# A change to a kernel

A Trainium2 kernel in Tile for eight cores. Each change is traced through the code before it is run; then its result is given, and at the end why.

## The inputs

From the reference program:

~~~python
kernel_name = 'mk_cond_seq_d1_seqx_r4_ce6ba9'
~~~

The reference program's inputs, by name, type and shape, before any split over the cores:

~~~text
x: bfloat16 [8, 256, 256]
cond_1024: bfloat16 [8, 256]
L0_cond_w_qkv: bfloat16 [256, 768]
L0_cond_b_qkv: bfloat16 [768]
L0_cond_w_proj: bfloat16 [256, 256]
L0_cond_b_proj: bfloat16 [256]
L0_cond_w_ada: bfloat16 [256, 1536]
L0_cond_b_ada: bfloat16 [1536]
L0_cond_w1: bfloat16 [256, 1024]
L0_cond_b1: bfloat16 [1024]
L0_cond_w2: bfloat16 [1024, 256]
L0_cond_b2: bfloat16 [256]
~~~

## The kernel

This version passes the check below.

~~~python
from contextlib import ExitStack
import concourse.bass as bass
from concourse import mybir
from concourse.kernels.custom_comms.operand import get_peer_info
from concourse.libnrt import PhysicalAddress
from concourse.masks import make_identity
F32 = mybir.dt.float32
BF16 = mybir.dt.bfloat16
ALU = mybir.AluOpType
ACT = mybir.ActivationFunctionType
AX = mybir.AxisListType
def input_shard_spec():
    return {
        "x": (("core_a", "core_b", "hbm"), None, None),
        "cond_1024": (("core_a", "core_b", "hbm"), None),
    }
def kernel(tc, ins, outs):
    nc = tc.nc
    x = ins["x"]
    cond = ins["cond_1024"]
    w_qkv, b_qkv = ins["L0_cond_w_qkv"], ins["L0_cond_b_qkv"]
    w_proj, b_proj = ins["L0_cond_w_proj"], ins["L0_cond_b_proj"]
    w_ada, b_ada = ins["L0_cond_w_ada"], ins["L0_cond_b_ada"]
    w1, b1 = ins["L0_cond_w1"], ins["L0_cond_b1"]
    w2, b2 = ins["L0_cond_w2"], ins["L0_cond_b2"]
    out = outs[0]
    EPS = 1e-6
    C, H, D, FF = 256, 16, 16, 1024
    mm = nc.tensor.matmul
    with (
        tc.sbuf_pool(name="const", bufs=1) as cp,
        tc.sbuf_pool(name="work", bufs=1) as wp,
        tc.sbuf_pool(name="pt", bufs=8) as ptp,
        tc.psum_pool(name="ps_s", bufs=3) as psS,
        tc.psum_pool(name="ps_m", bufs=1) as psM,
        tc.manual_schedule(),
        ExitStack() as stack,
    ):
        xt = cp.tile([128, 2, C], BF16, name="xt")
        ct = cp.tile([128, 2], BF16, name="ct")
        wa = [cp.tile([128, 2, n], BF16, name=f"wa{i}") for i, n in enumerate((512, 256, 512, 256))]
        wa_off = (0, 512, 768, 1280)
        wq = cp.tile([128, 2, 768], BF16, name="wq")
        wpr = cp.tile([128, 2, C], BF16, name="wpr")
        w1t = cp.tile([128, 2, FF], BF16, name="w1t")
        w2t = cp.tile([128, 8, C], BF16, name="w2t")
        ba = cp.tile([128, 128], BF16, name="ba")
        bq = cp.tile([128, 128], BF16, name="bq")
        b1t = cp.tile([128, 128], BF16, name="b1t")
        bp = cp.tile([128, C], BF16, name="bp")
        b2t = cp.tile([128, C], BF16, name="b2t")
        ones = cp.tile([128, 128], BF16, name="ones")
        zer = cp.tile([128, 512], BF16, name="zer")
        ident = cp.tile([128, 128], BF16, name="ident")
        mhalf = cp.tile([128, 2], F32, name="mhalf")
        pmask = cp.tile([128, 2], F32, name="pmask")
        vaug = wp.tile([128, 2, H, D + 1], BF16, name="vaug")
        st = [wp.tile([128, 9], F32, name=f"st{i}") for i in range(4)]
        tp0 = psS.tile([128, 2, 512], F32, name="tp0", tag="s")
        k0 = psS.tile([128, 2, 512], F32, name="k0", tag="s")
        tp1 = psS.tile([128, 2, 512], F32, name="tp1", tag="s")
        pm = [psM.tile([128, 512], F32, name=f"pm{i}") for i in range(2)]
        wada_v = w_ada.rearrange("(p j) n -> p j n", j=2)
        def load_wa(i):
            nc.sync.dma_start(out=wa[i][:], in_=wada_v[:, :, wa_off[i] : wa_off[i] + wa[i].shape[2]])
        def row(ap):
            return ap.rearrange("(o n) -> o n", o=1)
        def rows(ap):
            return ap.rearrange("(c p) -> c p", p=128)
        def pick(c, n=128):
            return ident[:, c : c + 1].broadcast_to([128, n])
        res = [wp.tile([128, C], BF16, name=f"resb{j}") for j in range(2)]
        every = [wp.tile([128, 8, C], BF16, name=f"every{j}") for j in range(2)]
        out_v = out.rearrange("b (p j) c -> p j b c", j=2)
        BODY = (mybir.EngineType.PE, mybir.EngineType.Activation, mybir.EngineType.DVE, mybir.EngineType.Pool)
        ENGINES = (mybir.EngineType.Pool, mybir.EngineType.SP)
        NARM = 256
        def send(j):
            for arm in tc.SwitchCoreId(ENGINES, n=NARM):
                rank = arm.logical % 8
                chip = [PhysicalAddress(arm.pa.node_id, arm.pa.rid, pnc) for pnc in range(8)]
                root = next(pa for pa in chip if pa.to_logical() % 8 == 0)
                masks = {pa.to_logical() % 8: get_peer_info(pa, root).peer_dma_mask for pa in chip}
                if j == 0 and rank == 0:
                    coll.wait_entry_barrier(synchronizes=[])
                if rank == 0:
                    nc.sync.dma_start(out=out_v[:, j, 0, :], in_=res[j][:])
                    coll.wait_inc(coll.sems[j], sum(masks[r].bit_count() for r in range(1, 8)), acquire=[every[j][:, 1:, :]])
                    nc.sync.dma_start(out=out_v[:, j, 1:, :], in_=every[j][:, 1:, :])
                else:
                    coll.remote_dma(
                        every[j][:, rank, :],
                        res[j][:],
                        remote_sem=coll.sems[j],
                        pid=root.pnc,
                        routing_id=root.rid,
                        dma_engine_mask=masks[rank],
                    )
        nc.vector.memzero(bq[:])
        nc.vector.memzero(ba[:])
        nc.sync.dma_start(out=xt[:], in_=x[0].rearrange("(p j) c -> p j c", j=2))
        nc.scalar.dma_start(out=ct[:], in_=cond[0].rearrange("(p j) -> p j", j=2))
        load_wa(0)
        nc.sync.dma_start(out=wq[:], in_=w_qkv.rearrange("(k p) n -> p k n", p=128))
        nc.vector.memzero(zer[:])
        nc.gpsimd.dma_start(out=ba[0:12, :], in_=rows(b_ada))
        nc.gpsimd.dma_start(out=bq[0:6, :], in_=rows(b_qkv))
        make_identity(nc, ident[:])
        nc.vector.memset(mhalf[:], -0.5)
        for i in range(4):
            nc.vector.memset(st[i][:, 6:8], 0.0)
            nc.vector.memset(st[i][:, 8:9], C * EPS)
        nc.vector.memset(ones[:], 1.0)
        nc.vector.memzero(bp[:])
        nc.vector.memzero(b1t[:])
        nc.vector.memset(vaug[:, :, :, D : D + 1], 1.0)
        for i in (2, 1, 3):
            load_wa(i)
        nc.sync.dma_start(out=wpr[:], in_=w_proj.rearrange("(k p) n -> p k n", p=128))
        nc.sync.dma_start(out=bp[0:1, :], in_=row(b_proj))
        nc.sync.dma_start(out=w2t[:], in_=w2.rearrange("(k p) n -> p k n", p=128))
        nc.sync.dma_start(out=b1t[0:8, :], in_=rows(b1))
        nc.sync.dma_start(out=w1t[:], in_=w1.rearrange("(k p) n -> p k n", p=128))
        def dummy(n, ps):
            for _ in range(n):
                mm(ps, zer[:, 0:128], zer[:, 0 : ps.shape[1]], start=True, stop=True)
        dummy(20, pm[1][:, 0:144])
        touched = {}
        def bank(tile, b, inst):
            for o in touched.get((tile, 1 - b), ()):
                if o.ins.engine == inst.ins.engine:
                    continue
                tc.declare_no_dep(inst.ins, o.ins, reason="other PSUM bank of the tile")
            touched.setdefault((tile, b), []).append(inst)
            return inst
        coll = stack.enter_context(tc.collective(replica_groups=[list(range(8))], shared_outs=[every[0][:], every[1][:]], sems=2))
        en = wp.tile([128, 2], F32, name="en")
        sc = wp.tile([128, 2], BF16, name="sc")
        mv1 = wp.tile([128, 2, 2], F32, name="mv1")
        rs1 = wp.tile([128, 2], F32, name="rs1")
        xc = wp.tile([128, 2, C], BF16, name="xc")
        nc.scalar.activation(en[:], ct[:], ACT.Exp, scale=-1.0)
        for j in range(2):
            nc.vector.bn_stats(st[j][:, 0:6], xt[:, j, :])
            if j == 0:
                nc.vector.tensor_scalar(en[:], en[:], 1.0, None, ALU.add)
            else:
                nc.vector.reciprocal(en[:], en[:])
            nc.vector.bn_aggr(mv1[:, j, :], st[j][:])
            nc.gpsimd.tensor_tensor(rs1[:, j : j + 1], mv1[:, j, 1:2], mhalf[:, 0:1], ALU.pow)
        nc.gpsimd.dma_start(out=b2t[:], in_=row(b2).broadcast_to([128, C]))
        nc.vector.tensor_tensor(sc[:], ct[:], en[:], ALU.mult)
        for j in range(2):
            nc.vector.tensor_scalar(xc[:, j, :], xt[:, j, :], mv1[:, j, 0:1], None, ALU.subtract)
        idv = ident[:].rearrange("p (s e d) -> p s e d", s=4, e=2)
        def mod_mm(i, c0, ps, main):
            if not main:
                mm(ps, ba[:], ident[:, c0 : c0 + 4], start=True, stop=False, skip_group_check=True)
                return
            for col in range(4):
                for j in range(2):
                    mm(ps[:, col : col + 1], wa[i][:, j, col * 128 : (col + 1) * 128], sc[:, j : j + 1], start=False, stop=(j == 1), skip_group_check=True)
        def mod_evac(ps, name):
            m = wp.tile([128, 4], F32, name=name)
            nc.vector.tensor_copy(m[:, 0:2], ps[:, 0:2])
            nc.vector.tensor_scalar(m[:, 2:4], ps[:, 2:4], 1.0, None, ALU.add)
            return m
        def gate_mm(i, c0, ps, first):
            for b in range(2):
                mm(ps[:, b * 128 : (b + 1) * 128], pick(c0 + b), ba[:], start=(first and b == 0), stop=False, skip_group_check=True)
            for j in range(2):
                mm(ps, sc[:, j : j + 1].broadcast_to([128, 128]), wa[i][:, j, :], start=False, stop=(j == 1), skip_group_check=True)
        q0 = [pm[0][:, 0:128], tp1[:, 0, 128:256]]
        k1, q1 = pm[1][:, 0:256], pm[1][:, 256:512]
        def acc(ps, lhs, rhs, stop):
            return mm(ps, lhs, rhs, start=False, stop=stop, skip_group_check=True)
        def preset(ps, t, n, start):
            return mm(ps, bq[:], pick(t, n), start=start, stop=False, skip_group_check=True)
        mod_mm(0, 0, pm[1][:, 0:4], False)
        dummy(4, tp1[:, 0, 0:144])
        mod_mm(0, 0, pm[1][:, 0:4], True)
        for kc in range(2):
            bank("k0", kc, preset(k0[:, kc, 0:128], 2, 128, True))
        preset(q0[0], 0, 128, True)
        diag = wp.tile([128, 2, 128], BF16, name="diag")
        hT = wp.tile([128, 2, 256], BF16, name="hT")
        for j, tp in enumerate((tp0, tp1)):
            if j == 1:
                mod1 = mod_evac(pm[1][:, 0:4], "mod1")
            nc.vector.tensor_scalar(diag[:, j, :], ident[:], rs1[:, j : j + 1], None, ALU.mult)
            for cc in range(2):
                bank(f"tp{j}", cc, mm(tp[:, cc, 0:128], xc[:, j, cc * 128 : (cc + 1) * 128], diag[:, j, :], start=True, stop=True))
        for e in range(2):
            nc.vector.tensor_reduce(pmask[:, e : e + 1], idv[:, :, e, :], AX.XY, ALU.add)
        for j, tp in enumerate((tp0, tp1)):
            js = slice(j * 128, (j + 1) * 128)
            bank(f"tp{j}", 0, nc.vector.tensor_scalar(hT[:, 0, js], tp[:, 0, 0:128], mod1[:, 2:3], mod1[:, 0:1], ALU.mult, ALU.add))
            bank(f"tp{j}", 1, nc.scalar.activation(hT[:, 1, js], tp[:, 1, 0:128], ACT.Identity, bias=mod1[:, 1:2], scale=mod1[:, 3:4]))
        preset(k1, 3, 256, True)
        preset(q1, 1, 256, False)
        qT = wp.tile([128, 2, 256], BF16, name="qT")
        kTm = wp.tile([128, 2, 2, 256], BF16, name="kTm")
        def w_k(t, k):
            return wq[:, k, 256 + t * 128 : 384 + t * 128]
        def w_q(t, k):
            return wq[:, k, t * 128 : (t + 1) * 128]
        for j in range(2):
            js = slice(j * 128, (j + 1) * 128)
            if j == 1:
                bank("tp1", 0, preset(q0[1], 0, 128, True))
            for k in range(2):
                bank("k0", j, acc(k0[:, j, 0:128], w_k(0, k), hT[:, k, js], k == 1))
            for k in range(2):
                m = acc(q0[j], w_q(0, k), hT[:, k, js], k == 1)
                if j == 1:
                    bank("tp1", 0, m)
        for k in range(2):
            acc(k1, w_k(1, k), hT[:, k, :], k == 1)
        for k in range(2):
            acc(q1, w_q(1, k), hT[:, k, :], k == 1)
        def k_evac(out, ps, n):
            return nc.vector.tensor_tensor(out, ps.unsqueeze(1).broadcast_to([128, 2, n]), pmask[:].unsqueeze(2).broadcast_to([128, 2, n]), ALU.mult)
        bank("k0", 0, k_evac(kTm[:, 0, :, 0:128], k0[:, 0, 0:128], 128))
        nc.scalar.copy(qT[:, 0, 0:128], q0[0])
        bank("k0", 1, k_evac(kTm[:, 0, :, 128:256], k0[:, 1, 0:128], 128))
        bank("tp1", 0, nc.vector.tensor_copy(qT[:, 0, 128:256], q0[1]))
        pts = {}
        def scores(j, t):
            ss = [psS.tile([128, 2, 2, 2, 128], F32, name="s", tag="s") for _ in range(2)]
            for kc in range(2):
                for e in range(2):
                    for a in range(4):
                        lo = 32 * a
                        mm(
                            ss[a // 2][:, a % 2, e, kc, :],
                            kTm[lo : lo + 32, t, e, kc * 128 : (kc + 1) * 128],
                            qT[lo : lo + 32, t, j * 128 : (j + 1) * 128],
                            start=True,
                            stop=True,
                            tile_position=(lo, 0),
                        )
            for half in range(2):
                pt = ptp.tile([128, 2, 2, 2, 128], BF16, name="pt")
                if (j, t, half) == (1, 1, 1):
                    for a in range(2):
                        nc.scalar.activation(pt[:, a], ss[half][:, a], ACT.Exp, scale=0.25)
                else:
                    nc.scalar.activation(pt[:], ss[half][:], ACT.Exp, scale=0.25)
                pts[(j, t, half)] = pt
        rz = wp.tile([128, 2, 2, 8, 1], F32, name="rz")
        attn = [wp.tile([128, 2, 8, D], BF16, name=f"attn{j}") for j in range(2)]
        attnT = [wp.tile([128, 2, 128], BF16, name=f"attnT{j}") for j in range(2)]
        def av_slot(j, t):
            return pm[max(j, t)][:, 0:136].rearrange("p (h d) -> p h d", h=8)
        def values(j, t, half):
            av = av_slot(j, t)
            pt = pts[(j, t, half)]
            for a in range(2):
                for e in range(2):
                    hh = 2 * (2 * half + a) + e
                    for kc in range(2):
                        mm(av[:, hh, :], pt[:, a, e, kc, :], vaug[:, kc, 8 * t + hh, :], start=(kc == 0), stop=(kc == 1))
        def recip(j, t):
            av = av_slot(j, t)
            nc.vector.reciprocal(rz[:, j, t], av[:, :, D : D + 1])
        def scale_av(j, t):
            av = av_slot(j, t)
            nc.vector.tensor_tensor(attn[j][:, t, :, :], av[:, :, 0:D], rz[:, j, t].broadcast_to([128, 8, D]), ALU.mult)
        def normalize(j, t):
            recip(j, t)
            scale_av(j, t)
        def attn_T(j, t, slot, in_bank=lambda i: i):
            tpa = slot.bitcast(BF16)
            in_bank(nc.tensor.transpose(tpa, attn[j][:, t, :, :].rearrange("p h d -> p (h d)"), ident[:]))
            nc.vector.tensor_copy(attnT[j][:, t, :], tpa)
        hT2 = [wp.tile([128, 2, 128], BF16, name=f"hT2{j}") for j in range(2)]
        ge = [wp.tile([128, 8, 128], BF16, name=f"ge{j}") for j in range(2)]
        diag2 = wp.tile([128, 2, 128], BF16, name="diag2")
        xc2 = wp.tile([128, 2, C], BF16, name="xc2")
        hps = {}
        def hp_alloc(j):
            hps[j] = psS.tile([128, 8, 128], F32, name="hp", tag="s")
        def mlp1_bias(j, hf):
            cs = slice(4 * hf, 4 * hf + 4)
            pk = ident[:, cs].unsqueeze(2).broadcast_to([128, 4, 128])
            return bank(f"hp{j}", hf, mm(hps[j][:, cs, :], b1t[:], pk, start=True, stop=False, skip_group_check=True))
        def mlp1(j, lo, hi, ks=(0, 1), last=True):
            for k in ks:
                for c in range(lo, hi):
                    bank(f"hp{j}", c // 4, mm(hps[j][:, c, :], w1t[:, k, c * 128 : (c + 1) * 128], hT2[j][:, k, :], start=False, stop=(last and k == ks[-1]), skip_group_check=True))
        def mlp2(j, r, lo, hi):
            for c in range(lo, hi):
                i = mm(r, ge[j][:, c, :], w2g[:, c, :], start=False, stop=(c == 7), skip_group_check=True)
                if j == 1:
                    bank("fin", 0, i)
        def store(j, r):
            return nc.vector.tensor_tensor(res[j][:], r, b2g[:], ALU.add)
        def quarter(p):
            if p == 2:
                return "pm1", 0, pm[1][:, 256:512].rearrange("p (c q) -> p c q", c=2)
            j, b = (1, p) if p < 2 else (0, 1)
            return f"hp{j}", b, hps[j][:, 4 * b : 4 * b + 2, :]
        def mlp1_bias_q(p):
            key, b, ps = quarter(p)
            pk = ident[:, 2 * p : 2 * p + 2].unsqueeze(2).broadcast_to([128, 2, 128])
            bank(key, b, mm(ps, b1t[:], pk, start=True, stop=False, skip_group_check=True))
        def mlp1_q(p):
            key, b, ps = quarter(p)
            for k in range(2):
                for i in range(2):
                    c = 2 * p + i
                    bank(key, b, mm(ps[:, i, :], w1t[:, k, c * 128 : (c + 1) * 128], hT2[1][:, k, :], start=False, stop=(k == 1), skip_group_check=True))
        def gelu_q(p):
            key, b, ps = quarter(p)
            bank(key, b, nc.scalar.activation(ge[1][:, 2 * p : 2 * p + 2, :], ps, ACT.Gelu_apprx_tanh))
        def gelu(j, hf):
            bank(f"hp{j}", hf, nc.scalar.activation(ge[j][:, 4 * hf : 4 * hf + 4, :], hps[j][:, 4 * hf : 4 * hf + 4, :], ACT.Gelu_apprx_tanh))
        g12 = wp.tile([128, 2, C], F32, name="g12")
        g1, g2 = g12[:, 0, :], g12[:, 1, :]
        wpg = wp.tile([128, 2, C], BF16, name="wpg")
        bpg = wp.tile([128, C], BF16, name="bpg")
        w2g = wp.tile([128, 8, C], BF16, name="w2g")
        b2g = wp.tile([128, C], BF16, name="b2g")
        scores(0, 0)
        k_evac(kTm[:, 1], k1, 256)
        nc.vector.tensor_copy(qT[:, 1, :], q1)
        vps = pm[0][:].rearrange("p (k b n) -> p k b n", k=2, b=2)
        for b in range(2):
            mm(vps[:, :, b, :], pick(4 + b), bq[:].unsqueeze(1).broadcast_to([128, 2, 128]), start=(b == 0), stop=False, skip_group_check=True)
        for kc in range(2):
            for k in range(2):
                mm(pm[0][:, kc * 256 : (kc + 1) * 256], hT[:, k, kc * 128 : (kc + 1) * 128], wq[:, k, 512:768], start=False, stop=(k == 1), skip_group_check=True)
        nc.vector.tensor_copy(vaug[:, :, :, 0:D], pm[0][:].rearrange("p (k h d) -> p k h d", k=2, h=H))
        gate_mm(1, 4, pm[1][:, 0:256], True)
        nc.vector.tensor_copy(g1, pm[1][:, 0:256])
        nc.vector.tensor_tensor(bpg[:], bp[:], g1, ALU.mult)
        scores(0, 1)
        dummy(2, pm[0][:])
        gate_mm(3, 10, pm[1][:, 256:512], True)
        nc.vector.tensor_copy(g2, pm[1][:, 256:512])
        nc.vector.tensor_tensor(b2g[:], b2t[:], g2, ALU.mult)
        g1b, g2b = (g.unsqueeze(1).broadcast_to([128, 2, C]) for g in (g1, g2))
        def fold_w2(eng, q):
            eng.tensor_tensor(w2g[:, 2 * q : 2 * q + 2, :], w2t[:, 2 * q : 2 * q + 2, :], g2b, ALU.mult)
        nc.gpsimd.tensor_tensor(wpg[:], wpr[:], g1b, ALU.mult)
        for q in range(3):
            fold_w2(nc.gpsimd, q)
        mod_mm(2, 6, pm[0][:, 480:484], False)
        mod_mm(2, 6, pm[0][:, 480:484], True)
        values(0, 0, 0)
        values(0, 0, 1)
        normalize(0, 0)
        mod2 = mod_evac(pm[0][:, 480:484], "mod2")
        scores(1, 0)
        values(0, 1, 0)
        values(0, 1, 1)
        normalize(0, 1)
        dummy(1, pm[0][:])
        attn_T(0, 0, pm[0][:, 192:256])
        r0 = pm[0][:, 256:512]
        def residual(r, j, in_bank=lambda i: i):
            in_bank(mm(r, ident[:], xt[:, j, :], start=True, stop=False, skip_group_check=True))
            in_bank(mm(r, ones[:], bpg[:], start=False, stop=False, skip_group_check=True))
        def proj(r, j, t, in_bank=lambda i: i):
            in_bank(mm(r, attnT[j][:, t, :], wpg[:, t, :], start=False, stop=(t == 1), skip_group_check=True))
        def in_fin(b):
            return lambda i: bank("fin", b, i)
        attn_T(0, 1, pm[1][:, 192:256])
        scores(1, 1)
        residual(r0, 0)
        proj(r0, 0, 0)
        proj(r0, 0, 1)
        ls_mv = [wp.tile([128, 2], F32, name=f"ls{j}_mv") for j in range(2)]
        ls_rs = [wp.tile([128, 1], F32, name=f"ls{j}_rs") for j in range(2)]
        def stats(j, r):
            return nc.vector.bn_stats(st[2 + j][:, 0:6], r)
        def mean_var(j):
            nc.vector.bn_aggr(ls_mv[j][:], st[2 + j][:])
        def rstd(j):
            nc.gpsimd.tensor_tensor(ls_rs[j][:], ls_mv[j][:, 1:2], mhalf[:, 0:1], ALU.pow)
        def center(j, r):
            return nc.vector.tensor_scalar(xc2[:, j, :], r, ls_mv[j][:, 0:1], None, ALU.subtract)
        def diag_std(j):
            nc.vector.tensor_scalar(diag2[:, j, :], ident[:], ls_rs[j][:], None, ALU.mult)
        def ln2_T(j, cc, ps):
            return mm(ps, xc2[:, j, cc * 128 : (cc + 1) * 128], diag2[:, j, :], start=True, stop=True)
        def hT2_dve(j, src):
            return nc.vector.tensor_scalar(hT2[j][:, 0, :], src, mod2[:, 2:3], mod2[:, 0:1], ALU.mult, ALU.add)
        def hT2_act(j, src):
            return nc.scalar.activation(hT2[j][:, 1, :], src, ACT.Identity, bias=mod2[:, 1:2], scale=mod2[:, 3:4])
        values(1, 0, 0)
        values(1, 0, 1)
        stats(0, r0)
        recip(1, 0)
        mean_var(0)
        rstd(0)
        scale_av(1, 0)
        center(0, r0)
        fin = psS.tile([128, 2, 512], F32, name="fin", tag="s")
        r1 = fin[:, 0, 0:256]
        residual(r1, 1, in_fin(0))
        hp_alloc(0)
        mlp1_bias(0, 0)
        mlp1_bias(0, 1)
        gwarm = wp.tile([128, 1], BF16, name="gwarm")
        nc.scalar.activation(gwarm[:], mhalf[:, 0:1], ACT.Gelu_apprx_tanh)
        attn_T(1, 0, fin[:, 1, 384:448], in_fin(1))
        diag_std(0)
        values(1, 1, 0)
        tq0 = [fin[:, 1, 0:128], fin[:, 1, 128:256]]
        values(1, 1, 1)
        for cc in range(2):
            in_fin(1)(ln2_T(0, cc, tq0[cc]))
        hp_alloc(1)
        mlp1_bias_q(0)
        recip(1, 1)
        scale_av(1, 1)
        in_fin(1)(hT2_dve(0, tq0[0]))
        in_fin(1)(hT2_act(0, tq0[1]))
        proj(r1, 1, 0, in_fin(0))
        mlp1_bias_q(1)
        rzf = rz[:].rearrange("p j t h o -> p (j t h o)")
        bad = wp.tile([128, 2, 32], BF16, name="bad")
        nbad = wp.tile([1, 1], mybir.dt.int32, name="nbad")
        nc.gpsimd.tensor_scalar(bad[:, 0, :], rzf, 2.0**-80, None, ALU.is_lt)
        nc.gpsimd.tensor_scalar(bad[:, 1, :], rzf, 2.0**40, None, ALU.is_gt)
        fold_w2(nc.gpsimd, 3)
        attn_T(1, 1, pm[1][:, 192:256])
        mlp1(0, 0, 4, (0,), False)
        nb = pm[1][:, 0:64]
        mm(nb, ones[:], bad[:].rearrange("p b h -> p (b h)"), start=True, stop=True)
        nc.vector.tensor_reduce(nbad[:], nb[0:1, :], AX.X, ALU.max)
        proj(r1, 1, 1, in_fin(0))
        mlp1(0, 0, 4, (1,))
        gelu(0, 0)
        mlp1(0, 4, 8)
        mlp1_bias_q(2)
        def safe_attention():
            sm = wp.tile([128, 4, 256], F32, name="sm")
            pb = wp.tile([128, 4, 256], BF16, name="pb")
            pT = wp.tile([128, 8, 128], BF16, name="pT")
            mx = wp.tile([128, 4], F32, name="mx")
            sc4 = hps[0][:].rearrange("p (h x) q -> p h (x q)", h=4)
            for j in range(2):
                for t in range(2):
                    for half in range(2):
                        for a in range(2):
                            lo = 32 * (2 * half + a)
                            for e in range(2):
                                mm(
                                    sc4[:, 2 * a + e, :],
                                    qT[lo : lo + 32, t, j * 128 : (j + 1) * 128],
                                    kTm[lo : lo + 32, t, e, :],
                                    start=True,
                                    stop=True,
                                    tile_position=(lo, 0),
                                )
                        nc.vector.tensor_reduce(mx[:], sc4, AX.X, ALU.max)
                        nc.vector.tensor_tensor(sm[:], sc4, mx[:].unsqueeze(2).broadcast_to([128, 4, 256]), ALU.subtract)
                        nc.scalar.activation(pb[:], sm[:], ACT.Exp, scale=0.25)
                        tpp = hps[0][:, 0:4, :].rearrange("p c q -> p (c q)").bitcast(BF16).rearrange("p (h q) -> p h q", h=8)
                        for h in range(4):
                            for kc in range(2):
                                nc.tensor.transpose(tpp[:, 2 * h + kc, :], pb[:, h, kc * 128 : (kc + 1) * 128], ident[:])
                        nc.vector.tensor_copy(pT[:], tpp)
                        av = hps[0][:, 4, 0:68].rearrange("p (h d) -> p h d", h=4)
                        for h in range(4):
                            for kc in range(2):
                                mm(av[:, h, :], pT[:, 2 * h + kc, :], vaug[:, kc, 8 * t + 4 * half + h, :], start=(kc == 0), stop=(kc == 1))
                        rq = rz[:, j, t, 4 * half : 4 * half + 4, :]
                        nc.vector.reciprocal(rq, av[:, :, D : D + 1])
                        nc.vector.tensor_tensor(attn[j][:, t, 4 * half : 4 * half + 4, :], av[:, :, 0:D], rq.broadcast_to([128, 4, D]), ALU.mult)
                    attn_T(j, t, hps[0][:, 5, 0:64])
            for j, r in enumerate((r0, r1)):
                residual(r, j)
                for t in range(2):
                    proj(r, j, t)
                stats(j, r)
                mean_var(j)
                rstd(j)
                center(j, r)
            diag_std(0)
            tq = [hps[0][:, 0, :], hps[0][:, 4, :]]
            for cc in range(2):
                ln2_T(0, cc, tq[cc])
            hT2_dve(0, tq[0])
            hT2_act(0, tq[1])
            for hf in range(2):
                mlp1_bias(0, hf)
                mlp1(0, 4 * hf, 4 * hf + 4)
            gelu(0, 0)
        in_fin(0)(stats(1, r1))
        mean_var(1)
        rstd(1)
        in_fin(0)(center(1, r1))
        unsafe = nc.values_load(nbad[:], engines=BODY, min_val=0, max_val=128, skip_runtime_bounds_check_because="a sum of 128 zeros and ones")
        with tc.If(unsafe != 0, preferred_fallthrough_block=False, label="unsafe"):
            safe_attention()
        diag_std(1)
        tq1 = [hps[0][:, 0, :], fin[:, 1, 0:128]]
        gelu(0, 1)
        mlp2(0, r0, 0, 3)
        bank("hp0", 0, ln2_T(1, 0, tq1[0]))
        ln2_T(1, 1, tq1[1])
        hT2_dve(1, tq1[0])
        hT2_act(1, tq1[1])
        mlp2(0, r0, 3, 8)
        mlp1_bias_q(3)
        store(0, r0)
        send(0)
        for p in range(4):
            mlp1_q(p)
            gelu_q(p)
        for p in range(4):
            mlp2(1, r1, 2 * p, 2 * p + 2)
        in_fin(0)(store(1, r1))
        send(1)
~~~

## The check

Each version is built for the chip and then run in the instruction-level simulator with its race detector on. The run must end, and the outputs must be finite and agree with the reference within bounds. A version can fail by a data race, a semaphore race, a deadlock, NaN or inf, wrong values, a read of memory that it has not written, or a refusal by the build. The simulator fills memory that was never written with NaN and refuses most reads of bytes that still belong to an earlier tile. Tile gives a tile its slot at its first write; tiles of one tag take their slots in the order in which the code first writes them, while other ready work may be reordered; a deadlock over slots is found when the kernel is built.

## Change 1, to the kernel above

~~~diff
--- before.py
+++ after.py
@@ -140,6 +140,9 @@
         rs1 = wp.tile([128, 2], F32, name="rs1")
         xc = wp.tile([128, 2, C], BF16, name="xc")
         nc.scalar.activation(en[:], ct[:], ACT.Exp, scale=-1.0)
+        lane = wp.tile([128, 2], F32, name="lane")
+        nc.gpsimd.iota(lane[:], [[D, 2]], base=0, channel_multiplier=1, allow_small_or_imprecise_dtypes=True)
+        nc.gpsimd.tensor_scalar(pmask[:], lane[:], 2.0 * D, float(D), ALU.mod, ALU.is_lt)
         for j in range(2):
             nc.vector.bn_stats(st[j][:, 0:6], xt[:, j, :])
             if j == 0:
@@ -152,7 +155,6 @@
         nc.vector.tensor_tensor(sc[:], ct[:], en[:], ALU.mult)
         for j in range(2):
             nc.vector.tensor_scalar(xc[:, j, :], xt[:, j, :], mv1[:, j, 0:1], None, ALU.subtract)
-        idv = ident[:].rearrange("p (s e d) -> p s e d", s=4, e=2)
         def mod_mm(i, c0, ps, main):
             if not main:
                 mm(ps, ba[:], ident[:, c0 : c0 + 4], start=True, stop=False, skip_group_check=True)
@@ -181,7 +183,6 @@
         mod_mm(0, 0, pm[1][:, 0:4], True)
         for kc in range(2):
             bank("k0", kc, preset(k0[:, kc, 0:128], 2, 128, True))
-        preset(q0[0], 0, 128, True)
         diag = wp.tile([128, 2, 128], BF16, name="diag")
         hT = wp.tile([128, 2, 256], BF16, name="hT")
         for j, tp in enumerate((tp0, tp1)):
@@ -190,14 +191,13 @@
             nc.vector.tensor_scalar(diag[:, j, :], ident[:], rs1[:, j : j + 1], None, ALU.mult)
             for cc in range(2):
                 bank(f"tp{j}", cc, mm(tp[:, cc, 0:128], xc[:, j, cc * 128 : (cc + 1) * 128], diag[:, j, :], start=True, stop=True))
-        for e in range(2):
-            nc.vector.tensor_reduce(pmask[:, e : e + 1], idv[:, :, e, :], AX.XY, ALU.add)
+            if j == 0:
+                preset(q0[0], 0, 128, True)
         for j, tp in enumerate((tp0, tp1)):
             js = slice(j * 128, (j + 1) * 128)
             bank(f"tp{j}", 0, nc.vector.tensor_scalar(hT[:, 0, js], tp[:, 0, 0:128], mod1[:, 2:3], mod1[:, 0:1], ALU.mult, ALU.add))
             bank(f"tp{j}", 1, nc.scalar.activation(hT[:, 1, js], tp[:, 1, 0:128], ACT.Identity, bias=mod1[:, 1:2], scale=mod1[:, 3:4]))
         preset(k1, 3, 256, True)
-        preset(q1, 1, 256, False)
         qT = wp.tile([128, 2, 256], BF16, name="qT")
         kTm = wp.tile([128, 2, 2, 256], BF16, name="kTm")
         def w_k(t, k):
@@ -216,8 +216,6 @@
                     bank("tp1", 0, m)
         for k in range(2):
             acc(k1, w_k(1, k), hT[:, k, :], k == 1)
-        for k in range(2):
-            acc(q1, w_q(1, k), hT[:, k, :], k == 1)
         def k_evac(out, ps, n):
             return nc.vector.tensor_tensor(out, ps.unsqueeze(1).broadcast_to([128, 2, n]), pmask[:].unsqueeze(2).broadcast_to([128, 2, n]), ALU.mult)
         bank("k0", 0, k_evac(kTm[:, 0, :, 0:128], k0[:, 0, 0:128], 128))
@@ -322,6 +320,9 @@
         w2g = wp.tile([128, 8, C], BF16, name="w2g")
         b2g = wp.tile([128, C], BF16, name="b2g")
         scores(0, 0)
+        preset(q1, 1, 256, False)
+        for k in range(2):
+            acc(q1, w_q(1, k), hT[:, k, :], k == 1)
         k_evac(kTm[:, 1], k1, 256)
         nc.vector.tensor_copy(qT[:, 1, :], q1)
         vps = pm[0][:].rearrange("p (k b n) -> p k b n", k=2, b=2)
~~~

### Trace

1. Hunks in order.
 - Hunk 1 adds the SBUF tile `lane` [128,2] F32 (pool `wp`), a Pool `iota` into it, and a Pool `tensor_scalar` writing `pmask`.
 - Hunk 2 drops the view `idv`.
 - Hunk 3 removes `preset(q0[0], 0, 128, True)` from its place after the k0 presets.
 - Hunk 4 removes the two DVE reduces into `pmask` and puts `preset(q0[0], ...)` after the j == 0 transposes. Its bank is pm[0].
 - Hunk 5 removes `preset(q1, 1, 256, False)` after k1's preset; the bank is pm[1], columns 256:512.
 - Hunk 6 removes q1's two accumulating matmuls.
 - Hunk 7 puts q1's preset and matmuls after `scores(0, 0)`.

2. Is the new mask the old one? The old view split column c into s, e, d with sizes 4, 2, 16, so `pmask[p,e]` was 1 exactly when (p // 16) % 2 == e. The iota pattern `[[D, 2]]`, base 0, multiplier 1 gives lane[p,e] = p + 16e, taken mod 32 and compared with 16.
 - p = 0: values 0, 16 give 1, 0.
 - p = 15: 15, 31 give 1, 0.
 - p = 16: 16, 32→0 give 0, 1.
 - p = 69: 69→5, 85→21 give 1, 0.
 - p = 127: 127→31, 143→15 give 0, 1.
 All agree, and the largest value, 143, is exact in fp32.

3. Are the operands legal? Both new instructions touch only SBUF, and the Trainium skill's GPSIMD page names `iota` as work for that engine. Input and output of the `tensor_scalar` are F32 [128,2], and its two scalars and two ops follow the argument order of `hT`'s `ALU.mult, ALU.add`. The `mod` op on Pool is the least supported point: the Trainium skill does not say whether Pool takes it. Nothing printed shows a refusal, so this remains a small residual risk. `lane` adds 8 data bytes per partition, so no space sum is needed.

4. Who writes `lane` and `pmask` before the reads? The iota writes all 256 elements of `lane`. The Pool pair is adjacent, and issue order alone does not order all Q7 cores, but each core reads the same 16 partitions it wrote, and Tile records the RAW on `lane` besides. `pmask[:]` is fully written, and its first reader is `k_evac(kTm[:, 0, :, 0:128], ...)`, much later in the code, on DVE. That is a tracked cross-engine RAW. The next Pool neighbour is the `pow` into rs1, which depends on neither. `idv` has no remaining use.

5. Does moving q0[0]'s preset lose data or bits? The earlier writes are to pm[1], tp1 and k0; none is to pm[0]. The preset has start=True, bank pm[0], and its first accumulation is `acc(q0[j], w_q(0, k), ...)` at j = 0, after the whole loop. It therefore still precedes, and no other group is open in pm[0]. Its input `bq` was zeroed and loaded at the start. Closed. The tag "s" tiles keep their first-write order, since q0[0] lies in pm[0].

6. Can q1 accumulate onto stale bits? pm[1] first gets `dummy` on 0:144 and mod_mm on 0:4, then `preset(k1, 3, 256, True)`, whose start clears the bits of the whole bank and sets 0:256. The k1 accumulations touch 0:256 only. Scores write "s" tiles. When q1's preset (start=False) arrives, bits of 256:512 are clear, so it overwrites with the bias; k = 0 and k = 1 then add. No start occurs in pm[1] between. k1's finished data stays untouched, so the values are the same.

7. Does `k_evac(kTm[:, 1], k1, 256)` collide with q1's PE writes in the same bank? q1's matmuls now stand just before it. Neither goes through `bank()`, so no declared exemption covers them; Tile's same-bank tracking makes DVE wait. The later `gate_mm(1, 4, pm[1][:, 0:256], True)` clears bits after both DVE reads, again tracked.

8. Could scores(0,0) ahead of q1 deadlock? It needs kTm[:,0] and qT[:,0], from k0, q0[0] and q0[1], not q1. Its two tiles take slots from tp0, k0 and tp1, released after hT's reads, k0's `k_evac`s and the qT copy of q0[1]. These stand on DVE before the k1 evacuation. PE then goes to q1, DVE to k1. No wait points back. scores(0,1), the first reader of qT[:,1] and kTm[:,1], still follows both writers.

9. Do the exemptions in `bank()` change? The keys k0, tp0 and tp1 list the same accesses; the moved matmuls have none. The removed reduces carried no declared exemption, and the tracker supplies the waits on `pmask` by access. `preset`, `acc` and `w_q` are defined before the new q1 place.

10. The riskiest new access is q1's bias write after k1 has finished in the same bank. It is closed by `preset(k1, 3, 256, True)`, with no later start before q1 is read. The only open point is Pool's `mod`. The forecast is a pass.

Verdict before the run: it passes the check (chance of passing: 88 in 100).

### Result

The version was refused by the build.

~~~text
AssertionError: tensor_scalar on nc.gpsimd: op0=mod and op1=is_lt must each be one of bypass, add, subtract, mult, max, min, is_equal, is_gt, is_ge, is_le, is_lt, the Pool engine's TENSOR_SCALAR op set (neuron-cc: NCC_IXCG966 "Instruction engine check failed (Pool)"; a bit-vector op pair is a Vector-engine-only form there, NCC_IBIR766). not_equal and the bit-vector ops run on nc.vector.tensor_scalar; divide, pow, mod and abs_max on neither engine's tensor_scalar
~~~

## Trying a fix

Step 3 flagged this as an open risk: op0=mod in the Pool `tensor_scalar` writing `pmask`. The message allows mod on neither engine's tensor_scalar. Its listed is_ge and mult, with `tensor_tensor` subtractions of 128, 64 and 32, reduce `lane` (at most 143) modulo 32, keeping the mask on Pool.

~~~diff
--- before.py
+++ after.py
@@ -143,5 +143,9 @@
         lane = wp.tile([128, 2], F32, name="lane")
         nc.gpsimd.iota(lane[:], [[D, 2]], base=0, channel_multiplier=1, allow_small_or_imprecise_dtypes=True)
-        nc.gpsimd.tensor_scalar(pmask[:], lane[:], 2.0 * D, float(D), ALU.mod, ALU.is_lt)
+        lstep = wp.tile([128, 2], F32, name="lstep")
+        for m in (8.0 * D, 4.0 * D, 2.0 * D):
+            nc.gpsimd.tensor_scalar(lstep[:], lane[:], m, m, ALU.is_ge, ALU.mult)
+            nc.gpsimd.tensor_tensor(lane[:], lane[:], lstep[:], ALU.subtract)
+        nc.gpsimd.tensor_scalar(pmask[:], lane[:], float(D), None, ALU.is_lt)
         for j in range(2):
             nc.vector.bn_stats(st[j][:, 0:6], xt[:, j, :])
~~~

Values 0 to 143 fall below 128, then 64, then 32, all exact in fp32, so `is_lt` 16 gives the intended mask: 143 becomes 15 and gives 1 only for e = 1. `lstep` adds 8 data bytes per partition. Every operand keeps the same partitions, and Tile tracks the reuse. The small risk is the `iota` call, which the refusal may have hidden, or a fault in the moved matmuls. Chance of passing: 88 in 100.

The patched version passed the check.

The run confirms that the patched version builds and passes; it was not run on a chip. The patch cures the fault: `mod` is gone from the printed code, and `pmask` is still computed on Pool without the old reduces. It gives up only the single-instruction remainder, adding six Pool instructions and the tile `lstep` before the `pow` into `rs1`. The pass does not prove any hunk alone.

## Why change 1 failed

The deciding rule is the fixed op set of Pool's `tensor_scalar`, stated by the assertion and applied to each of its two ops separately while the instruction is being built. Slots, PSUM banks and event order play no part. Before the change, `pmask` came from `nc.vector.tensor_reduce` with `ALU.add` over `ident`, so no remainder was needed.

On a chip. The build refuses this version, so no program exists and nothing reaches a chip.

The trace in hindsight. Step 3 went wrong in its weighing. It reached the deciding point, then called it "a small residual risk" because "Nothing printed shows a refusal", which closes a legality question on the absence of a rule. The argument order matching `ALU.mult, ALU.add` says nothing about which ops an engine accepts.

The printed code gave a warning though not the rule. Its other Pool `tensor_scalar` calls use only `ALU.is_lt` and `ALU.is_gt`, its `ALU.pow` goes through `nc.gpsimd.tensor_tensor`, and no line of the kernel before the change uses `mod`. An op without precedent there deserved much more than the remaining 12 percent.

Step 1 counts seven hunks, but the diff has six: the removal of `preset(q1, 1, 256, False)` belongs to hunk 4, and the last two hunks are 5 and 6. The edits themselves are listed rightly. Steps 2, 6 and 7 hold. Step 5's list of earlier writes leaves out tp0, which the j == 0 matmuls write before the preset's new place; that is not pm[0], so its conclusion stands. The patched version keeps those moves.

Step 8 is imprecise: only two of the three slots were needed, so tp1's release need not precede `scores(0, 0)`. It also names q0[1] as an input, but `scores(0, 0)` reads only `qT[:, 0, 0:128]`, which comes from q0[0]. Not all the accesses it lists stand on DVE: the `nc.scalar.activation` reads of `tp[:, 1, 0:128]` and `nc.scalar.copy(qT[:, 0, 0:128], q0[0])` run on ScalarE. None of these waits on the moved q1 work, so its conclusion stands.

To carry over. When a change gives an instruction an ALU op that the kernel does not already use in that instruction on that engine, check the op against the op set of that instruction on that engine, op0 and op1 separately. Here `mod` is in neither engine's `tensor_scalar` set, while a remainder by a power of two over a small known range can be built from compares, multiplies and subtractions that Pool takes.
